# A change to a kernel

A Trainium2 kernel in raw Bass. Each change is traced through the code before it is run; then its result is given, and at the end why.

## The inputs

From the reference program:

~~~python
kernel_name = 'mk_adaln_ffn_d2_seqx_r4_42d1ac'
~~~

The reference program's inputs, by name, type and shape:

~~~text
x: float32 [16, 256, 256]
condB_zX: float32 [16]
condB_zY: float32 [16]
condB_zR: float32 [16]
itok_B_0_8: int32 [16]
L0_ffn_W_fc: float32 [1024, 256]
L0_ffn_b_fc: float32 [1024]
L0_ffn_A_fc: float32 [16, 256]
L0_ffn_B_fc: float32 [1024, 16]
L0_ffn_W_proj: float32 [256, 1024]
L0_ffn_b_proj: float32 [256]
L0_ffn_A_proj: float32 [16, 1024]
L0_ffn_B_proj: float32 [256, 16]
L1_cond_W1: float32 [10, 256, 64]
L1_cond_b1: float32 [10, 64]
L1_cond_W2: float32 [10, 64, 256]
L1_cond_b2: float32 [10, 256]
L1_cond_gamma: float32 [10, 256]
L1_cond_beta: float32 [10, 256]
L1_ffn_W_qkv: float32 [256, 768]
L1_ffn_b_qkv: float32 [768]
L1_ffn_W_gate: float32 [256, 8]
L1_ffn_b_gate: float32 [8]
L1_ffn_W_experts: float32 [8, 256, 256]
L1_ffn_b_experts: float32 [8, 256]
~~~

## The kernel

This version passes the check below. Parts that the changes do not touch are left out, as marked.

~~~python
from contextlib import ExitStack
import concourse.bass as bass
from concourse import mybir
ALU = mybir.AluOpType
ACT = mybir.ActivationFunctionType
AX = mybir.AxisListType
F32 = mybir.dt.float32
F32R = mybir.dt.float32r
BF16 = mybir.dt.bfloat16
I32 = mybir.dt.int32
P = 128
B, S, D = 16, 256, 256
F = 1024
H, HD = 16, 16
E = 8
# ... lines 16 to 18 left out
BT = 2
TOK = BT * S
STEPS = B // BT
NT = TOK // P
DC = D // P
FC = F // P
NH = BT * H
NG = NH // 4
VW = HD + 1
QMAX, QMIN = 127.0, -128.0
MAGIC = 1.5 * 2.0**23
LN_EPS = 1e-5
# ... lines 31 to 57 stand in the diff
    eng.wait_ge(sem, value)
def block_kernel(nc, a, out):
    scr = nc.dram_tensor("qk_parts", (2, 3, D, TOK), BF16, kind="Internal").ap()
    ctx = ExitStack()
    with ctx:
        top = [(nc.sbuf_base + 63) // 64 * 64]
        def sb(name, shape, dt=F32, at=None):
            n = 1
            for s in shape[1:]:
                n *= s
            n = (n * (2 if dt == BF16 else 4) + 63) // 64 * 64
            if at is None:
                at = top[0]
                top[0] += n
            t = nc.alloc_sbuf_tensor_at(name, shape, dt, offset=at)
            return t
# ... lines 74 to 77 left out
        def sem(name):
            return ctx.enter_context(nc.semaphore(name))
        ident = sb("ident", [P, P])
# ... lines 81 to 85 left out
        bex = sb("bex", [64, D], F32R)
        bias_cols = sb("bias_cols", [P, 12])
# ... lines 88 to 95 stand in the diff
        qk_parts = sb("qk_parts_sb", [P, 3, 4, TOK], BF16, at=h_at)
        qk_at = region(2 * H * TOK * 2)
        qs = sb("qs", [P, H, TOK], BF16, at=qk_at)
        ks = sb("ks", [P, H, TOK], BF16, at=qk_at + H * TOK * 2)
        act_h, act_l = sb("act_h", [P, DC, TOK], F32R), sb("act_l", [P, DC, TOK], F32R)
        x = sb("x", [P, NT, D + 2])
        u_at, d_at, t_at = region(4096), region(4096), region(4096)
        up = sb("up", [P, NT, D], at=u_at)
        wraw = sb("wraw", [P, 2, BT, D], at=u_at)
        y = sb("y", [P, NT, D], at=u_at)
        dn = sb("dn", [P, NT, D], at=d_at)
# ... lines 107 to 112 stand in the diff
        acc = sb("acc", [P, NT, D])
# ... lines 114 to 120 stand in the diff
        rden = sb("rden", [P, 2, 4, 1])
        nm = sb("nm", [P, 4, 2])
        bc = sb("bc", [P, BT, 3, D])
        w1_h, w1_l = sb("w1_h", [P, BT, DC, P], F32R), sb("w1_l", [P, BT, DC, P], F32R)
        w2_h, w2_l = sb("w2_h", [P, BT, D], F32R), sb("w2_l", [P, BT, D], F32R)
        b1c = sb("b1c", [P, BT])
        st = sb("st", [P, NT, 6])
        mv = sb("mv", [P, NT, 2])
        ve, rsd, rst = sb("ve", [P, NT]), sb("rsd", [P, NT]), sb("rst", [P, NT])
        lg, ge, gt, g2 = (sb(n, [P, NT, E]) for n in ("lg", "ge", "gt", "g2"))
        eq, s1, s2, cmb = (sb(n, [P, NT, E]) for n in ("eq", "s1", "s2", "cmb"))
# ... lines 132 to 144 left out
        b_fcn = sb("b_fcn", [P, FC, R], at=qk_at + 23616)
        b_pjn = sb("b_pjn", [P, DC, R], at=qk_at + 24128)
        bt_pj = sb("bt_pj", [R, D], at=qk_at + 24256)
        bias_rows = sb("bias_rows", [12, P], at=qk_at + 25600)
        bex_raw = sb("bex_raw", [64, D], at=qk_at + 26112)
# ... lines 150 to 160 stand in the diff
        bex_loaded = sem("bex_loaded")
        bex_zeroed = sem("bex_zeroed")
# ... lines 163 to 171 left out
        v_step = sem("v_step")
        p_step = sem("p_step")
# ... lines 174 to 179 stand in the diff
        h_ready = sem("h_ready")
        x1_ready = sem("x1_ready")
        xb2_ready = sem("xb2_ready")
        lang_loaded = sem("lang_loaded")
        lang_split = sem("lang_split")
# ... lines 185 to 191 stand in the diff
        parts_ready = sem("parts_ready")
        scr_written = sem("scr_written")
        qk_loaded = [sem(f"qk_loaded{b}") for b in range(BT)]
# ... lines 195 to 198 left out
        moe_added = sem("moe_added")
        gen_full = sem("gen_full")
        main_step = sem("main_step")
        att_step = sem("att_step")
        s_ready = sem("s_ready")
# ... lines 204 to 210 stand in the diff
        ot_used = sem("ot_used")
        att_added = sem("att_added")
        stored = sem("stored")
        settled = {n: sem(f"settled_{n}") for n in ("sp", "pool", "pe", "dve")}
        def settle(eng, name):
            eng.sem_inc(settled[name], 1)
        DONE = {}
        for c in range(DC):
            DONE[("CT", c)] = (at_ready, 3 * DC, c)
            DONE[("XT", c)] = (at_ready, 3 * DC, DC + c)
            DONE[("ZT", c)] = (at_ready, 3 * DC, 2 * DC + c)
        for f in range(FC):
            DONE[("FC", f)] = (g_ready, FC, f)
        for t in range(NT):
            DONE[("PJ", t)] = (x1_ready, NT, t)
# ... lines 226 to 234 stand in the diff
            eng.wait_ge(gen_full, k * NU + UNITS.index(unit) + 1)
# ... lines 236 to 243 stand in the diff
            sp.dma_start(wfc_n[:], a["L0_ffn_W_fc"].rearrange("(c p) d -> p c d", p=P)).then_inc(w_loaded, 16)
            sp.dma_start(a_fc[:], a["L0_ffn_A_fc"]).then_inc(lora_loaded, 16)
            sp.dma_start(b_fcn[:], a["L0_ffn_B_fc"].rearrange("(c p) r -> p c r", p=P)).then_inc(lora_loaded, 16)
            sp.dma_start(wpj_n[:], a["L0_ffn_W_proj"].rearrange("(c p) f -> p c f", p=P)).then_inc(w_loaded, 16)
            sp.dma_start(a_pj[:], a["L0_ffn_A_proj"]).then_inc(lora_loaded, 16)
            sp.dma_start(b_pjn[:], a["L0_ffn_B_proj"].rearrange("(c p) r -> p c r", p=P)).then_inc(lora_loaded, 16)
            sp.dma_start(bias_rows[0:8, :], a["L0_ffn_b_fc"].rearrange("(c p) -> c p", p=P)).then_inc(bias_loaded, 16)
            sp.dma_start(bias_rows[8:12, :], a["L1_ffn_b_qkv"][0:2 * D].rearrange("(c p) -> c p", p=P)).then_inc(bias_loaded, 16)
            for dst, src in ((bpj_bc[:], a["L0_ffn_b_proj"]), (bvg_bc[:, 0:D], a["L1_ffn_b_qkv"][2 * D:3 * D]),
                             (bvg_bc[:, D:D + E], a["L1_ffn_b_gate"])):
                sp.dma_start(dst, src.partition_broadcast(P)).then_inc(bias_loaded, 16)
            for i, n in enumerate(("condB_zX", "condB_zY", "condB_zR")):
                sp.dma_start(z_all[:, i, :], a[n].partition_broadcast(P)).then_inc(bias_loaded, 16)
            sp.dma_start(wqkv_n[:], a["L1_ffn_W_qkv"].rearrange("(c p) n -> p c n", p=P)).then_inc(rest_loaded, 16)
            sp.dma_start(wg_n[:], a["L1_ffn_W_gate"].rearrange("(c p) n -> p c n", p=P)).then_inc(rest_loaded, 16)
            for c in range(DC):
                sp.dma_start(wex_n[:, c], a["L1_ffn_W_experts"][:, c * P:(c + 1) * P, :].rearrange("e p f -> p e f"))\
                    .then_inc(rest_loaded, 16)
            sp.wait_ge(bex_zeroed, 1)
# ... lines 263 to 271 stand in the diff
                                         min_val=0, max_val=L - 1)
                    w1 = a["L1_cond_W1"][bass.ds(lang, 1)].rearrange("l (c p) a -> p (l c) a", p=P)
                    w2 = a["L1_cond_W2"][bass.ds(lang, 1)].rearrange("l a h -> (l a) h")
                    b1 = a["L1_cond_b1"][bass.ds(lang, 1)].rearrange("l a -> a l")
                    for half in range(2):
                        sp.dma_start(wraw[:, 0, b].rearrange("p (c m) -> p c m", c=DC)[:, :, half * A:(half + 1) * A], w1)\
                            .then_inc(lang_loaded, 16)
                        sp.dma_start(wraw[half * A:(half + 1) * A, 1, b], w2).then_inc(lang_loaded, 16)
                        with nc.allow_non_contiguous_dma(reason="one bias for each partition"):
                            sp.dma_start(b1c[half * A:(half + 1) * A, b:b + 1], b1).then_inc(lang_loaded, 16)
# ... lines 282 to 298 stand in the diff
                        for c in range(8):
                            sp.dma_start(dst[16 * c:16 * c + 16, :, b * S:(b + 1) * S],
# ... lines 301 to 312 stand in the diff
            nc.gpsimd.memset(ident[:], 0.0).then_inc(p_step, 1)
            nc.gpsimd.memset(bex_raw[:], 0.0).then_inc(bex_zeroed, 1)
            pool.wait_ge(p_step, 1)
            nc.gpsimd.affine_select(out=ident[:], in_=ident[:], compare_op=ALU.not_equal, fill=1.0, base=0,
# ... lines 317 to 319 left out
            nc.gpsimd.memset(val[:], 0.0).then_inc(p_step, 1)
            pool.wait_ge(p_step, 2)
            nc.gpsimd.memset(val[:, :, 0:H * VW].rearrange("p t (h w) -> p t h w", w=VW)[:, :, :, HD:VW], 1.0)
            nc.gpsimd.memset(cs[:].bitcast(F32), 0.0).then_inc(consts_made, 1)
            for i in range(2):
# ... lines 325 to 333 stand in the diff
                def link(ins):
                    n[0] += 1
                    ins.then_inc(p_step, 1)
                    pool.wait_ge(p_step, base + n[0])
                    settle(pool, "pool")
                wait(pool, x1_ready, k * NT)
# ... lines 340 to 344 left out
                wait(pool, at_ready, k * 3 * DC)
                settle(pool, "pool")
                for b in range(BT):
                    t0, t1 = 2 * b, 2 * b + 1
                    pool.dma_start(up[1:P, t0], xs[b, 0:P - 1]).then_inc(x_loaded, 16)
                    pool.dma_start(up[0:1, t0], xs[b, 1:2]).then_inc(x_loaded, 16)
                    pool.dma_start(up[:, t1], xs[b, P - 1:2 * P - 1]).then_inc(x_loaded, 16)
                    pool.dma_start(dn[:, t0], xs[b, 1:P + 1]).then_inc(x_loaded, 16)
                    pool.dma_start(dn[0:P - 1, t1], xs[b, P + 1:2 * P]).then_inc(x_loaded, 16)
                    pool.dma_start(dn[P - 1:P, t1], xs[b, 2 * P - 2:2 * P - 1]).then_inc(x_loaded, 16)
                nc.gpsimd.tensor_copy(z_cur[:], z_all[:, :, bass.ds(k * BT, BT)])
                pool.wait_ge(x_loaded, 16 * 14 * (k + 1))
                settle(pool, "pool")
# ... lines 358 to 392 stand in the diff
                main(k)
        @block.tensor
        def _(pe):
            def mm(o, l, r, start=True, stop=True):
                return pe.matmul(o, l, r, start=start, stop=stop)
# ... lines 398 to 404 left out
            def bank():
                wait(pe, setup_ev, job[0] - 7)
# ... lines 407 to 417 left out
            pe.wait_ge(bias_loaded, 16 * 8)
            o = bank()
            pe.transpose(o[:, 0:12], bias_rows[:], ident[0:12, 0:12]).then_inc(setup_pe, 1)
# ... lines 421 to 440 left out
            for f2 in range(FC // 2):
                o = bank()
                for i in range(2):
                    f = 2 * f2 + i
                    for c in range(DC):
                        ins = pe.transpose(o[:, i * D + c * P:i * D + (c + 1) * P],
                                           tq1[:, c * F + f * P:c * F + (f + 1) * P], ident[:])
                ins.then_inc(setup_pe, 1)
            pe.wait_ge(setup_ev, job[0])
            pe.wait_ge(wts_ready, 1)
# ... lines 451 to 466 stand in the diff
                    else:
                        pe.wait_ge(z_ready, (k + 1) * NT)
                        src = y
                    for t in range(NT):
                        ins = pe.transpose(o[:, t * P:(t + 1) * P], src[:, t, i * P:(i + 1) * P], ident[:])
                elif kind == "FC":
                    pe.wait_ge(at_ready, k * 3 * DC + DC)
# ... lines 474 to 476 left out
                elif kind == "PJ":
                    pe.wait_ge(h_ready, (k + 1) * FC)
# ... lines 479 to 482 left out
                elif kind == "A1":
                    pe.wait_ge(at_ready, k * 3 * DC + 2 * DC)
# ... lines 485 to 490 left out
                elif kind == "A2":
# ... lines 492 to 494 left out
                    ins = mm(o[:, 0:D], rs[:, tok], w2_l[:, i // 2], False, True)
                elif kind == "V":
                    pe.wait_ge(at_ready, (k + 1) * 3 * DC)
                    tok = slice(i * P, (i + 1) * P)
                    for c in range(DC):
# ... lines 500 to 505 stand in the diff
                elif kind == "CB":
                    pe.wait_ge(comb_ready, k + 1)
                    settle(pe, "pe")
                    for t in range(NT):
                        ins = pe.transpose(o[0:64, t * P:(t + 1) * P], cs[:, t].bitcast(F32), ident[:])
# ... lines 511 to 521 left out
            def scores(j, n):
# ... lines 523 to 536 stand in the diff
                                           prob[:, n % 2, qt, kt * P:(kt + 1) * P], ident[:])
                ins.then_inc(pt_full, 1)
# ... lines 539 to 575 stand in the diff
        def _(act):
            def hi(dst, src):
                nc.scalar.activation(dst, src, ACT.Copy).then_inc(hi_ready, 1)
# ... lines 579 to 583 left out
            for c in range(DC):
                for half in range(2):
                    act.wait_ge(setup_pe, 12 + 2 * c + half + 1)
                    hi(wfc_h[:, c, half * 512:(half + 1) * 512], banks[(12 + 2 * c + half) % 8][:])
            for f2 in range(FC // 2):
                act.wait_ge(setup_pe, 16 + f2 + 1)
                hi(wpj_h[:, 2 * f2:2 * f2 + 2], banks[(16 + f2) % 8][:].rearrange("p (f o) -> p f o", f=2))
# ... lines 591 to 597 stand in the diff
                    full(act, k, u)
                    wait(act, h_ready, k * FC + i - 1)
                    signal(nc.scalar.activation(gel[:, i % 2], psum(u)[:], ACT.Gelu, bias=bias_cols[:, i:i + 1]), u)
                elif kind == "A1":
                    full(act, k, u)
                    act.wait_ge(lang_loaded, 16 * 18 * (k + 1))
                    for b in range(BT):
                        tok = slice(b * S, (b + 1) * S)
                        ins = nc.scalar.activation(r1[:, tok], psum(u)[:, tok], ACT.Relu, bias=b1c[:, b:b + 1])
                    signal(ins, u)
# ... lines 608 to 615 stand in the diff
                elif kind == "CB":
                    full(act, k, u)
                    signal(nc.scalar.activation(cbt[:], psum(u)[0:64, :], ACT.Copy), u)
            def exps(j, n):
# ... lines 620 to 642 stand in the diff
        def _(dve):
            n0 = [0]
            def link0(ins):
                n0[0] += 1
                ins.then_inc(v_step, 1)
                dve.wait_ge(v_step, n0[0])
            for half in range(2):
                dve.wait_ge(setup_pe, half + 1)
                nc.vector.tensor_copy(bt_fc[:, half * 512:(half + 1) * 512], banks[half][0:R, :]).then_inc(setup_ev, 1)
            dve.wait_ge(setup_pe, 3)
            nc.vector.tensor_copy(bt_pj[:], banks[2][0:R, 0:D]).then_inc(setup_ev, 1)
            dve.wait_ge(setup_pe, 4)
# ... lines 655 to 660 stand in the diff
                                        apply_absolute_value=True).then_inc(amax_part, 1)
            def quantized(i, w, low_rank):
                dve.wait_ge(amax_all, i + 1)
                m = amax[:, 2 + i:3 + i]
                link0(nc.vector.tensor_scalar(m, m, 1.0 / QMAX, None, ALU.mult))
# ... lines 666 to 673 left out
                for jb in range(4):
                    b = 4 + 4 * i + jb
                    dve.wait_ge(setup_pe, b + 1)
                    dst = (tq2 if i == 0 else tq1)
                    ins = nc.vector.scalar_tensor_tensor(dst[:, jb * 512:(jb + 1) * 512], banks[b % 8][:], 2.0,
# ... lines 679 to 682 left out
            dve.sem_inc(eff_ready, 1)
            quantized(1, wpj_n, 1)
            dve.sem_inc(eff_ready, 1)
# ... lines 686 to 689 left out
            for jb in range(8):
                dve.wait_ge(hi_ready, 4 + jb + 1)
                o = banks[(12 + jb) % 8]
                if jb < 4:
                    c, half = divmod(jb, 2)
                    w = slice(half * 512, (half + 1) * 512)
                    ins = nc.vector.tensor_tensor(wfc_l[:, c, w], o[:], wfc_h[:, c, w].bitcast(F32), ALU.subtract)
                else:
                    f = 2 * (jb - 4)
                    ins = nc.vector.tensor_tensor(wpj_l[:, f:f + 2], o[:].rearrange("p (f o) -> p f o", f=2),
                                                  wpj_h[:, f:f + 2].bitcast(F32), ALU.subtract)
                ins.then_inc(setup_ev, 1)
            nc.vector.tensor_tensor(wex_l[:], wex_n[:], wex_h[:].bitcast(F32), ALU.subtract)
            dve.wait_ge(bex_loaded, 64)
            link0(nc.vector.tensor_copy(bex[:], bex_raw[:]))
            nc.vector.tensor_tensor(bex[32:64], bex_raw[32:64], bex[32:64].bitcast(F32), ALU.subtract)\
# ... lines 706 to 715 stand in the diff
                ins.then_inc(main_step, 1)
# ... lines 717 to 724 stand in the diff
                    dve.wait_ge(g_ready, k * FC + i + 1)
                    link(k, nc.vector.tensor_copy(hid_h[:, i], gel[:, i % 2]))
                    nc.vector.tensor_tensor(hid_l[:, i], gel[:, i % 2], hid_h[:, i].bitcast(F32), ALU.subtract)\
                        .then_inc(h_ready, 1)
                elif kind == "PJ":
# ... lines 730 to 732 left out
                elif kind == "A1":
                    dve.wait_ge(r1_ready, k + 1)
                    link(k, nc.vector.tensor_copy(rs[:], r1[:]))
                    nc.vector.tensor_tensor(rs[A:P], r1[A:P], rs[A:P].bitcast(F32), ALU.subtract).then_inc(rs_ready, 1)
# ... lines 737 to 744 left out
                elif kind == "V":
                    full(dve, k, u)
                    nc.vector.tensor_tensor(val[:, i, 0:H * VW].rearrange("p (h w) -> p h w", w=VW)[:, :, 0:HD],
                                            o[:, 0:D].rearrange("p (h d) -> p h d", d=HD),
                                            bvg_bc[:, 0:D].rearrange("p (h d) -> p h d", d=HD), ALU.add)
# ... lines 750 to 776 stand in the diff
                return v.unsqueeze(2).to_broadcast([P, NT, E])
            def gate_shift(k):
                dve.wait_ge(v_ready, (k + 1) * NT)
                link(k, nc.vector.tensor_reduce(gm[:], lg[:], AX.X, ALU.max))
                nc.vector.tensor_tensor(lg[:], lg[:], wide(gm[:]), ALU.subtract).then_inc(lg_ready, 1)
            def gate_top2(k):
                dve.wait_ge(ge_ready, k + 1)
                link(k, nc.vector.tensor_reduce(gm[:], ge[:], AX.X, ALU.add))
                link(k, nc.vector.reciprocal(gm[:], gm[:]))
                link(k, nc.vector.tensor_tensor(gt[:], ge[:], wide(gm[:]), ALU.mult))
                for g, s in ((gt, s1), (g2, s2)):
                    link(k, nc.vector.tensor_reduce(gm[:], g[:], AX.X, ALU.max))
                    link(k, nc.vector.tensor_tensor(eq[:], g[:], wide(gm[:]), ALU.is_equal))
                    link(k, nc.vector.tensor_tensor(eq[:], eq[:], rank_row[:].unsqueeze(1).to_broadcast([P, NT, E]),
                                                    ALU.mult))
                    link(k, nc.vector.tensor_reduce(gm[:], eq[:], AX.X, ALU.max))
                    link(k, nc.vector.tensor_tensor(s[:], eq[:], wide(gm[:]), ALU.is_equal))
                    if g is gt:
                        link(k, nc.vector.scalar_tensor_tensor(g2[:], s1[:], -2.0, gt[:], ALU.mult, ALU.add))
                link(k, nc.vector.tensor_tensor(s1[:], s1[:], s2[:], ALU.add))
                link(k, nc.vector.tensor_tensor(cmb[:], s1[:], gt[:], ALU.mult))
                nc.vector.tensor_copy(cs[:, :, 0:E], cmb[:])
                link(k, nc.vector.tensor_copy(cs[:, :, 32:32 + E], cmb[:]))
                nc.vector.tensor_tensor(cs[:, :, E:2 * E], cmb[:], cs[:, :, 0:E].bitcast(F32), ALU.subtract)
                nc.vector.tensor_tensor(cs[:, :, 32 + E:32 + 2 * E], cmb[:], cs[:, :, 0:E].bitcast(F32), ALU.subtract)\
                    .then_inc(comb_ready, 1)
            def split_languages(k):
                dve.wait_ge(lang_loaded, 16 * 18 * (k + 1))
                w1 = wraw[:, 0].rearrange("p b (c m) -> p b c m", c=DC)
                nc.vector.tensor_copy(w1_h[:], w1)
                link(k, nc.vector.tensor_copy(w2_h[:], wraw[:, 1]))
                nc.vector.tensor_tensor(w1_l[:], w1, w1_h[:].bitcast(F32), ALU.subtract)
                nc.vector.tensor_tensor(w2_l[:], wraw[:, 1], w2_h[:].bitcast(F32), ALU.subtract).then_inc(lang_split, 1)
            def normalize(k):
                link(k, nc.vector.tensor_scalar(ve[:], mv[:, :, 1], LN_EPS, None, ALU.add))
                link(k, nc.vector.tensor_scalar(rsd[:].bitcast(I32), ve[:].bitcast(I32), -0.5, RSQRT_SEED,
                                                ALU.mult, ALU.add))
                for _ in range(4):
                    link(k, nc.vector.scalar_tensor_tensor(rst[:], rsd[:], -0.5, rsd[:], ALU.mult, ALU.mult))
# ... lines 816 to 830 stand in the diff
                s[0] += 1
                ins.then_inc(att_step, 1)
                dve.wait_ge(att_step, j * A_STEP + s[0])
# ... lines 834 to 875 stand in the diff
        "L0_ffn_B_fc", "L0_ffn_W_proj", "L0_ffn_b_proj", "L0_ffn_A_proj", "L0_ffn_B_proj", "L1_cond_W1",
# ... lines 877 to 891 left out
~~~

## The check

Each version is built for the chip and then run in the instruction-level simulator with its race detector on. The run must end, and the outputs must be finite and agree with the reference within bounds. A version can fail by a data race, a semaphore race, a deadlock, NaN or inf, wrong values, a read of memory that it has not written, or a refusal by the build. The simulator fills memory that was never written with NaN and refuses most reads of bytes that still belong to an earlier tile.

## Change 1, to the kernel above

~~~diff
--- before.py
+++ after.py
@@ -31,27 +31,40 @@
 RSQRT_SEED = 1597463007.0
 Q_PART = (0, 0, 1, 1, 0, 2, 1, 2)
 K_PART = (0, 1, 0, 1, 2, 0, 2, 1)
-FFN_UNITS = [("CT", c) for c in range(DC)] + [("FC", f) for f in range(FC)]
-MID_UNITS = (
-    [("PJ", t) for t in range(NT)]
+FREE_WORK = [("W", 0), ("ST", 0), ("SPLIT", 0), ("LN", 0)]
+SLOTTED = (
+    [("W", 0), ("ST", 0)]
+    + [("CT", c) for c in range(DC)]
+    + [("FC", f) for f in range(FC)]
+    + [("PJ", t) for t in range(NT)]
     + [("XT", c) for c in range(DC)]
-    + [("A1", 0)]
+    + [("SPLIT", 0), ("A1", 0)]
     + [("A2", t) for t in range(NT)]
+    + [("LN", 0)]
     + [("ZT", c) for c in range(DC)]
+    + [("QK", m) for m in range(4)]
+    + [("V", t) for t in range(NT)]
 )
-END_UNITS = [("V", t) for t in range(NT)] + [("QK", m) for m in range(4)] + [("CB", 0)]
-for _t in range(NT):
-    END_UNITS += [("MB", _t)] + [("ME", 4 * _t + q) for q in range(4)]
-UNITS = FFN_UNITS + MID_UNITS + END_UNITS
+EXPERTS = [("ME", 0), ("ME", 1), ("ME", 2), ("CB", 0), ("ME", 3), ("MB", 0)]
+for _t in range(1, NT):
+    EXPERTS += [("ME", 4 * _t + q) for q in range(4)] + [("MB", _t)]
+UNITS = [u for u in SLOTTED + EXPERTS if u not in FREE_WORK]
 NU = len(UNITS)
-SLOT = {("CT", 0): 1, ("CT", 1): 1, ("PJ", 0): 5, ("PJ", 1): 8, ("PJ", 2): 11, ("PJ", 3): 14,
-        ("XT", 0): 17, ("XT", 1): 17, ("A1", 0): 19, ("A2", 0): 21, ("A2", 1): 21, ("A2", 2): 22,
-        ("A2", 3): 22, ("ZT", 0): 28, ("ZT", 1): 28}
-for _f in range(FC):
-    SLOT[("FC", _f)] = 3
-SPLIT_SLOT = 4
-LN_SLOT = 23
-NSLOT = NH + 3
+FIRST_SLOT = {"W": [0], "ST": [3], "CT": [4, 4], "FC": [6] * 8, "PJ": [8, 10, 12, 14], "XT": [15, 15],
+              "SPLIT": [15], "A1": [17], "A2": [18, 18, 19, 19], "LN": [19], "ZT": [24, 24],
+              "QK": [26, 28, 30, 32], "V": [35, 35, 36, 36]}
+SLOT = {(kind, i): n for kind, at in FIRST_SLOT.items() for i, n in enumerate(at)}
+NSLOT = NH + 5
+BANK = {}
+for _i, _u in enumerate(u for u in UNITS if u not in EXPERTS):
+    BANK[_u] = 6 + _i % 2
+for _i, _u in enumerate(EXPERTS):
+    BANK[_u] = (0, 1, 6, 7)[_i % 4]
+def before(u):
+    at = UNITS.index(u)
+    for i in range(at - 1, at - NU - 1, -1):
+        if BANK[UNITS[i]] == BANK[u]:
+            return UNITS[i], i < 0
 def wait(eng, sem, value):
     if isinstance(value, int) and value <= 0:
         return
@@ -88,8 +101,8 @@
         bpj_bc = sb("bpj_bc", [P, D])
         bvg_bc = sb("bvg_bc", [P, D + E])
         rank_row = sb("rank_row", [P, E])
-        z_all = sb("z_all", [P, 3, B])
-        z_cur = sb("z_cur", [P, 3, BT])
+        z_all = sb("z_all", [P, 4, B])
+        z_cur = sb("z_cur", [P, 4, BT])
         h_at = region(2 * FC * TOK * 4)
         hid_h = sb("hid_h", [P, FC, TOK], F32R, at=h_at)
         hid_l = sb("hid_l", [P, FC, TOK], F32R, at=h_at + FC * TOK * 4)
@@ -107,6 +120,7 @@
         xb2 = sb("xb2", [P, NT, D], at=d_at)
         lap = sb("lap", [P, NT, D], at=t_at)
         gel = sb("gel", [P, 2, TOK], at=t_at)
+        qf = sb("qf", [P, 2, TOK], at=t_at)
         r1 = sb("r1", [P, TOK], at=t_at)
         rs = sb("rs", [P, TOK], F32R, at=t_at + TOK * 4)
         x1 = sb("x1", [P, NT, D])
@@ -114,7 +128,6 @@
         val = sb("val", [P, NT, H * VW + 16])
         p_at, pts_at = region(4096), region(4096)
         prob = sb("prob", [P, 2, 2, S], at=p_at)
-        qf = sb("qf", [P, 2, TOK], at=p_at)
         pts = sb("pts", [P, 2, 2, S], at=pts_at)
         ovs = sb("ovs", [P, S])
         tmp = sb("tmp", [P, 2, 4, HD])
@@ -150,11 +163,11 @@
         bt_fc = sb("bt_fc", [R, F], at=p_at)
         a_pj = sb("a_pj", [R, F], at=pts_at)
         banks = [ctx.enter_context(nc.psum_tensor(f"bank{i}", [P, 512], F32)) for i in range(8)]
-        sc = banks[0:3]
-        pt = banks[3:5]
-        ov = banks[5]
-        gen = banks[6:8]
+        sc = banks[0:2]
+        pt = banks[2:4]
+        ov = banks[4:6]
         w_loaded = sem("w_loaded")
+        z_made = sem("z_made")
         lora_loaded = sem("lora_loaded")
         rest_loaded = sem("rest_loaded")
         bias_loaded = sem("bias_loaded")
@@ -174,6 +187,9 @@
         x_loaded = sem("x_loaded")
         c_ready = sem("c_ready")
         xb_ready = sem("xb_ready")
+        sums_ready = sem("sums_ready")
+        w_ready = sem("w_ready")
+        wx_ready = sem("wx_ready")
         ah_ready = sem("ah_ready")
         at_ready = sem("at_ready")
         g_ready = sem("g_ready")
@@ -185,7 +201,6 @@
         r1_ready = sem("r1_ready")
         rs_ready = sem("rs_ready")
         y_ready = sem("y_ready")
-        zn_ready = sem("zn_ready")
         z_ready = sem("z_ready")
         v_ready = sem("v_ready")
         qf_ready = sem("qf_ready")
@@ -204,7 +219,7 @@
         nm_ready = sem("nm_ready")
         p_ready = sem("p_ready")
         pt_full = sem("pt_full")
-        pts_ready = [sem(f"pts_ready{i}") for i in range(2)]
+        pts_ready = sem("pts_ready")
         pv_done = sem("pv_done")
         ovs_ready = sem("ovs_ready")
         ot_ready = sem("ot_ready")
@@ -226,9 +241,9 @@
             DONE[("A2", t)] = (y_ready, NT, t)
             DONE[("V", t)] = (v_ready, NT, t)
             DONE[("QK", t)] = (qf_ready, 4, t)
-            DONE[("MB", t)] = (moe_added, 5 * NT, 5 * t)
             for q in range(4):
-                DONE[("ME", 4 * t + q)] = (moe_added, 5 * NT, 5 * t + q + 1)
+                DONE[("ME", 4 * t + q)] = (moe_added, 5 * NT, 5 * t + q)
+            DONE[("MB", t)] = (moe_added, 5 * NT, 5 * t + 4)
         DONE[("A1", 0)] = (r1_ready, 1, 0)
         DONE[("CB", 0)] = (combt_ready, 1, 0)
         def full(eng, k, unit):
@@ -236,8 +251,8 @@
         def signal(ins, unit):
             ins.then_inc(DONE[unit][0], 1)
         def psum(unit):
-            return gen[UNITS.index(unit) % 2]
-        P_CREDIT, PT_CREDIT, PV_CREDIT = 3, 2, 2
+            return banks[BANK[unit]]
+        P_CREDIT, PT_CREDIT, PTS_CREDIT, PV_CREDIT, OT_CREDIT = 2, 2, 2, 2, 2
         block = ctx.enter_context(nc.Block())
         @block.sync
         def _(sp):
@@ -263,9 +278,7 @@
             for r in (0, 8, 32, 40):
                 sp.dma_start(bex_raw[r:r + E, :], a["L1_ffn_b_experts"]).then_inc(bex_loaded, 16)
             def languages(k):
-                sp.wait_ge(c_ready, k + 1)
-                settle(sp, "sp")
-                wait(sp, z_ready, k * NT)
+                sp.wait_ge(at_ready, k * 3 * DC + DC)
                 settle(sp, "sp")
                 for b in range(BT):
                     lang = sp.value_load(a["itok_B_0_8"].rearrange("(o n) -> o n", o=1)[:, bass.ds(k * BT + b, 1)],
@@ -282,17 +295,17 @@
                     for i, n in enumerate(("L1_cond_b2", "L1_cond_gamma", "L1_cond_beta")):
                         sp.dma_start(bc[:, b, i], a[n][bass.ds(lang, 1)].rearrange("l h -> (l h)").partition_broadcast(P))\
                             .then_inc(lang_loaded, 16)
-            def stores(j):
-                for b in range(BT):
-                    sp.wait_ge(att_added, j * NG + (b + 1) * NG // BT)
-                    settle(sp, "sp")
-                    sp.dma_start(out[bass.ds(j * BT + b, 1)].rearrange("b (t p) d -> p (b t) d", p=P),
-                                 acc[:, 2 * b:2 * b + 2]).then_inc(stored, 16)
-            def stack(k):
+            def store(j, b):
+                sp.wait_ge(att_added, j * NG + (b + 1) * NG // BT)
+                settle(sp, "sp")
+                sp.dma_start(out[bass.ds(j * BT + b, 1)].rearrange("b (t p) d -> p (b t) d", p=P),
+                             acc[:, 2 * b:2 * b + 2]).then_inc(stored, 16)
+            def write_parts(k):
                 for m in range(4):
                     sp.wait_ge(parts_ready, 4 * k + m + 1)
                     sp.dma_start(scr[m // 2, :, (m % 2) * P:(m % 2 + 1) * P, :].rearrange("s p t -> p s t"),
                                  qk_parts[:, :, m, :]).then_inc(scr_written, 16)
+            def read_parts(k):
                 sp.wait_ge(scr_written, 64 * (k + 1))
                 for b in range(BT):
                     for i, (dst, part) in enumerate(((qs, Q_PART), (ks, K_PART))):
@@ -301,12 +314,16 @@
                                          scr[i, part[c], :, b * S:(b + 1) * S].rearrange("(h d) t -> d h t", d=HD))\
                                 .then_inc(qk_loaded[b], 16)
             languages(0)
-            stack(0)
+            write_parts(0)
+            read_parts(0)
             with sp.Fori(1, STEPS) as k:
                 languages(k)
-                stores(k - 1)
-                stack(k)
-            stores(STEPS - 1)
+                store(k - 1, 0)
+                write_parts(k)
+                store(k - 1, 1)
+                read_parts(k)
+            store(STEPS - 1, 0)
+            store(STEPS - 1, 1)
             sp.wait_ge(stored, 16 * BT * STEPS)
         @block.gpsimd
         def _(pool):
@@ -325,9 +342,9 @@
                 pool.wait_ge(amax_part, i + 1)
                 nc.gpsimd.partition_all_reduce(amax[:, 2 + i:3 + i], amax[:, i:i + 1], P,
                                                bass.bass_isa.ReduceOp.max).then_inc(amax_all, 1)
-            pool.wait_ge(bias_loaded, 16 * 8)
+            pool.wait_ge(z_made, 1)
             xi = x[:, :, 1:D + 1]
-            N_STEP = 14
+            N_STEP = 1
             def main(k):
                 base = 2 + k * N_STEP
                 n = [0]
@@ -358,35 +375,16 @@
                 nc.gpsimd.tensor_copy(x[:, :, 0:1], x[:, :, 2:3])
                 link(nc.gpsimd.tensor_copy(x[:, :, D + 1:D + 2], x[:, :, D - 1:D]))
                 nc.gpsimd.tensor_tensor(dn[:], up[:], dn[:], ALU.add)
-                link(nc.gpsimd.tensor_tensor(lap[:], x[:, :, 0:D], x[:, :, 2:D + 2], ALU.add))
-                link(nc.gpsimd.tensor_scalar(up[:], xi, -2.0, None, ALU.mult))
-                nc.gpsimd.tensor_tensor(dn[:], dn[:], up[:], ALU.add)
-                link(nc.gpsimd.tensor_tensor(lap[:], lap[:], up[:], ALU.add))
-                for b in range(BT):
-                    ts = slice(2 * b, 2 * b + 2)
-                    nc.gpsimd.tensor_scalar(dn[:, ts], dn[:, ts], z_cur[:, 1, b:b + 1], None, ALU.mult)
-                    ins = nc.gpsimd.tensor_scalar(lap[:, ts], lap[:, ts], z_cur[:, 0, b:b + 1], None, ALU.mult)
-                link(ins)
-                link(nc.gpsimd.tensor_tensor(lap[:], lap[:], dn[:], ALU.add))
-                link(nc.gpsimd.tensor_scalar(dn[:], xi, -1.0, 1.0, ALU.mult, ALU.add))
-                link(nc.gpsimd.tensor_tensor(dn[:], dn[:], xi, ALU.mult))
-                for b in range(BT):
-                    ts = slice(2 * b, 2 * b + 2)
-                    ins = nc.gpsimd.tensor_scalar(dn[:, ts], dn[:, ts], z_cur[:, 2, b:b + 1], None, ALU.mult)
-                link(ins)
-                nc.gpsimd.tensor_tensor(dn[:], lap[:], dn[:], ALU.add).then_inc(c_ready, 1)
+                wait(pool, parts_ready, k * 4)
+                nc.gpsimd.tensor_tensor(lap[:], x[:, :, 0:D], x[:, :, 2:D + 2], ALU.add).then_inc(sums_ready, 1)
+                pool.wait_ge(w_ready, k + 1)
+                nc.gpsimd.tensor_tensor(up[:], up[:], xi, ALU.mult).then_inc(wx_ready, 1)
                 nc.gpsimd.tensor_tensor(xi, xi, bpj_bc[:].unsqueeze(1).to_broadcast([P, NT, D]), ALU.add)\
                     .then_inc(xb_ready, 1)
                 pool.wait_ge(lang_loaded, 16 * 18 * (k + 1))
                 for t in range(NT):
                     pool.wait_ge(x1_ready, k * NT + t + 1)
                     nc.gpsimd.tensor_tensor(xb2[:, t], x1[:, t], bc[:, t // 2, 0], ALU.add).then_inc(xb2_ready, 1)
-                for t in range(NT):
-                    pool.wait_ge(zn_ready, k * NT + t + 1)
-                    link(nc.gpsimd.tensor_tensor(y[:, t], y[:, t], bc[:, t // 2, 1], ALU.mult))
-                    nc.gpsimd.tensor_tensor(y[:, t], y[:, t], bc[:, t // 2, 2], ALU.add).then_inc(z_ready, 1)
-                while n[0] < N_STEP:
-                    link(nc.gpsimd.tensor_copy(z_cur[:, 0, 0:1], z_cur[:, 0, 0:1]))
                 assert n[0] == N_STEP, n[0]
             main(0)
             with pool.Fori(1, STEPS) as k:
@@ -451,16 +449,17 @@
             pe.sem_inc(pt_full, PT_CREDIT)
             pe.sem_inc(pv_done, PV_CREDIT)
             def unit(k, u):
+                if u in FREE_WORK:
+                    return
                 kind, i = u
-                at = UNITS.index(u)
-                prev = UNITS[at - 2]
-                s, n, place = DONE[prev]
-                wait(pe, s, (k if at >= 2 else k - 1) * n + place + 1)
+                prev, earlier = before(u)
+                done, n, place = DONE[prev]
+                wait(pe, done, (k - 1 if earlier else k) * n + place + 1)
                 o = psum(u)
                 if kind in ("CT", "XT", "ZT"):
                     if kind == "CT":
                         pe.wait_ge(c_ready, k + 1)
-                        src = dn
+                        src = up
                     elif kind == "XT":
                         pe.wait_ge(x1_ready, (k + 1) * NT)
                         src = x1
@@ -500,6 +499,7 @@
                         ins = mm3(o[:, 0:D + E], act_h[:, c, tok], act_l[:, c, tok], wvg_h[:, c], wvg_l[:, c],
                                   c == 0, c == DC - 1)
                 elif kind == "QK":
+                    pe.wait_ge(at_ready, (k + 1) * 3 * DC)
                     w = slice(i * P, (i + 1) * P)
                     for c in range(DC):
                         ins = mm3(o[:], wqk_h[:, c, w], wqk_l[:, c, w], act_h[:, c], act_l[:, c], c == 0, c == DC - 1)
@@ -523,14 +523,16 @@
                 b, h = divmod(n, H)
                 if h == 0:
                     pe.wait_ge(qk_loaded[b], 256 * (j + 1))
-                pe.wait_ge(p_ready, j * NH + n + 1 - 3 + P_CREDIT)
+                if n == 0:
+                    pe.wait_ge(moe_added, 5 * NT * (j + 1))
+                pe.wait_ge(p_ready, j * NH + n - 1 + P_CREDIT)
                 for qt in range(2):
                     q0 = b * S + qt * P
-                    ins = mm(sc[n % 3][:, qt * S:(qt + 1) * S], qs[:, h, q0:q0 + P], ks[:, h, b * S:(b + 1) * S])
+                    ins = mm(sc[n % 2][:, qt * S:(qt + 1) * S], qs[:, h, q0:q0 + P], ks[:, h, b * S:(b + 1) * S])
                 ins.then_inc(s_ready, 1)
             def turn(j, n):
                 pe.wait_ge(p_ready, j * NH + n + 1 + P_CREDIT)
-                pe.wait_ge(pts_ready[n % 2], j * NH // 2 + n // 2 + 1)
+                pe.wait_ge(pts_ready, j * NH + n - 1 + PTS_CREDIT)
                 for kt in range(2):
                     for qt in range(2):
                         ins = pe.transpose(pt[n % 2][:, kt * S + qt * P:kt * S + (qt + 1) * P],
@@ -539,37 +541,37 @@
             def values(j, n):
                 b, h = divmod(n, H)
                 g, q = divmod(n, 4)
-                pe.wait_ge(pts_ready[n % 2], j * NH // 2 + n // 2 + 2)
+                pe.wait_ge(pts_ready, j * NH + n + 1 + PTS_CREDIT)
                 if q == 0:
-                    pe.wait_ge(ot_used, j * NG + g + 1)
+                    pe.wait_ge(ot_used, j * NG + g - 1 + OT_CREDIT)
                 for kt in range(2):
-                    ins = mm(ov[32 * q:32 * q + 32, 0:S], val[:, 2 * b + kt, h * VW:h * VW + 32],
+                    ins = mm(ov[g % 2][32 * q:32 * q + 32, 0:S], val[:, 2 * b + kt, h * VW:h * VW + 32],
                              pts[:, n % 2, kt], kt == 0, kt == 1)
                 ins.then_inc(pv_done, 1)
             def turn_back(j, g):
                 pe.wait_ge(ovs_ready, j * NG + g + 1)
                 for qt in range(2):
-                    ins = pe.transpose(ov[:, S + qt * P:S + (qt + 1) * P], ovs[:, qt * P:(qt + 1) * P], ident[:])
+                    ins = pe.transpose(ov[g % 2][:, S + qt * P:S + (qt + 1) * P], ovs[:, qt * P:(qt + 1) * P], ident[:])
                 ins.then_inc(ot_ready, 1)
             def slots(k, j):
                 for n in range(NSLOT):
                     if n < NH:
                         scores(j, n)
+                    if 2 <= n < NH + 2:
+                        turn(j, n - 2)
+                    if 3 <= n < NH + 3:
+                        values(j, n - 3)
+                    if n >= 7 and n % 4 == 3:
+                        turn_back(j, (n - 7) // 4)
                     if k is not None:
-                        for u in FFN_UNITS + MID_UNITS:
+                        for u in SLOTTED:
                             if SLOT[u] == n:
                                 unit(k, u)
-                    if n >= 6 and (n - 3) % 4 == 3:
-                        turn_back(j, (n - 3) // 4)
-                    if 1 <= n <= NH:
-                        turn(j, n - 1)
-                    if 2 <= n <= NH + 1:
-                        values(j, n - 2)
-            for u in UNITS:
+            for u in SLOTTED + EXPERTS:
                 unit(0, u)
             with pe.Fori(1, STEPS) as k:
                 slots(k, k - 1)
-                for u in END_UNITS:
+                for u in EXPERTS:
                     unit(k, u)
             slots(None, STEPS - 1)
         @block.scalar
@@ -591,7 +593,13 @@
             act.sem_inc(p_ready, P_CREDIT)
             def unit(k, u):
                 kind, i = u
-                if kind in ("CT", "XT", "ZT"):
+                if kind == "W":
+                    act.wait_ge(sums_ready, k + 1)
+                    for b in range(BT):
+                        ins = nc.scalar.activation(up[:, 2 * b:2 * b + 2], x[:, 2 * b:2 * b + 2, 1:D + 1], ACT.Identity,
+                                                   scale=z_cur[:, 2, b:b + 1], bias=z_cur[:, 3, b:b + 1])
+                    ins.then_inc(w_ready, 1)
+                elif kind in ("CT", "XT", "ZT"):
                     full(act, k, u)
                     nc.scalar.activation(act_h[:, i], psum(u)[:], ACT.Copy).then_inc(ah_ready, 1)
                 elif kind == "FC":
@@ -608,8 +616,10 @@
                 elif kind == "QK":
                     full(act, k, u)
                     wait(act, parts_ready, 4 * k + i - 1)
-                    signal(nc.scalar.activation(qf[:, i % 2], psum(u)[:], ACT.Identity, bias=bias_cols[:, 8 + i:9 + i],
-                                                scale=0.25 if i < 2 else 1.0), u)
+                    for dst in (qk_parts[:, 0, i], qf[:, i % 2]):
+                        ins = nc.scalar.activation(dst, psum(u)[:], ACT.Identity, bias=bias_cols[:, 8 + i:9 + i],
+                                                   scale=0.25 if i < 2 else 1.0)
+                    signal(ins, u)
                 elif u == ("V", NT - 1):
                     act.wait_ge(lg_ready, k + 1)
                     nc.scalar.activation(ge[:], lg[:], ACT.Exp).then_inc(ge_ready, 1)
@@ -620,23 +630,31 @@
                 act.wait_ge(nm_ready, j * NH + n + 1)
                 act.wait_ge(pt_full, j * NH + n - 1 + PT_CREDIT)
                 for qt in range(2):
-                    ins = nc.scalar.activation(prob[:, n % 2, qt], sc[n % 3][:, qt * S:(qt + 1) * S], ACT.Exp,
+                    ins = nc.scalar.activation(prob[:, n % 2, qt], sc[n % 2][:, qt * S:(qt + 1) * S], ACT.Exp,
                                                bias=nm[:, n % 4, qt:qt + 1])
                 ins.then_inc(p_ready, 1)
+            def copy_turned(j, n):
+                act.wait_ge(pt_full, j * NH + n + 1 + PT_CREDIT)
+                act.wait_ge(pv_done, j * NH + n - 1 + PV_CREDIT)
+                nc.scalar.activation(pts[:, n % 2].rearrange("p a b -> p (a b)"), pt[n % 2][:], ACT.Copy)\
+                    .then_inc(pts_ready, 1)
             def slots(k, j):
                 for n in range(NSLOT):
+                    if 2 <= n < NH + 2:
+                        copy_turned(j, n - 2)
                     if n < NH:
                         exps(j, n)
                     if k is not None:
-                        for u in FFN_UNITS + MID_UNITS:
+                        for u in SLOTTED:
                             if SLOT[u] == n:
                                 unit(k, u)
             act.wait_ge(wts_ready, 1)
-            for u in UNITS:
+            act.sem_inc(pts_ready, PTS_CREDIT)
+            for u in SLOTTED + EXPERTS:
                 unit(0, u)
             with act.Fori(1, STEPS) as k:
                 slots(k, k - 1)
-                for u in END_UNITS:
+                for u in EXPERTS:
                     unit(k, u)
             slots(None, STEPS - 1)
         @block.vector
@@ -655,6 +673,9 @@
             nc.vector.tensor_copy(bias_cols[:], banks[3][:, 0:12]).then_inc(setup_ev, 1)
             dve.wait_ge(setup_ev, 4)
             link0(nc.vector.tensor_scalar(bias_cols[:, 8:10], bias_cols[:, 8:10], 0.25, None, ALU.mult))
+            link0(nc.vector.tensor_tensor(z_all[:, 3], z_all[:, 0], z_all[:, 1], ALU.add))
+            link0(nc.vector.scalar_tensor_tensor(z_all[:, 3], z_all[:, 3], -2.0, z_all[:, 2], ALU.mult, ALU.add))
+            nc.vector.tensor_scalar(z_all[:, 2], z_all[:, 2], -1.0, None, ALU.mult).then_inc(z_made, 1)
             dve.wait_ge(w_loaded, 32)
             for i, w in enumerate((wfc_n, wpj_n)):
                 nc.vector.tensor_reduce(amax[:, i:i + 1], w[:].rearrange("p c d -> p (c d)"), AX.X, ALU.max,
@@ -706,10 +727,8 @@
                 .then_inc(wts_ready, 1)
             dve.wait_ge(wts_ready, 1)
             dve.wait_ge(consts_made, 1)
-            for i in range(2):
-                dve.sem_inc(pts_ready[i], 1)
-            dve.sem_inc(ot_used, 1)
-            M_STEP = 78
+            dve.sem_inc(ot_used, OT_CREDIT)
+            M_STEP = 76
             m = [0]
             def link(k, ins):
                 m[0] += 1
@@ -717,8 +736,22 @@
                 dve.wait_ge(main_step, k * M_STEP + m[0])
             def unit(k, u):
                 kind, i = u
-                o = psum(u)
-                if kind in ("CT", "XT", "ZT"):
+                o = None if u in FREE_WORK else psum(u)
+                if kind == "ST":
+                    dve.wait_ge(wx_ready, k + 1)
+                    for c, src in enumerate((lap, dn)):
+                        for b in range(BT):
+                            ts = slice(2 * b, 2 * b + 2)
+                            ins = nc.vector.scalar_tensor_tensor(up[:, ts], src[:, ts], z_cur[:, c, b:b + 1], up[:, ts],
+                                                                 ALU.mult, ALU.add)
+                        if c == 0:
+                            link(k, ins)
+                    ins.then_inc(c_ready, 1)
+                elif kind == "SPLIT":
+                    split_languages(k)
+                elif kind == "LN":
+                    normalize(k)
+                elif kind in ("CT", "XT", "ZT"):
                     dve.wait_ge(ah_ready, DONE[u][1] * k + DONE[u][2] + 1)
                     signal(nc.vector.tensor_tensor(act_l[:, i], o[:], act_h[:, i].bitcast(F32), ALU.subtract), u)
                 elif kind == "FC":
@@ -750,27 +783,27 @@
                     signal(nc.vector.tensor_tensor(lg[:, i], o[:, D:D + E], bvg_bc[:, D:D + E], ALU.add), u)
                     if i == NT - 1:
                         gate_shift(k)
+                        gate_top2(k)
                 elif kind == "QK":
                     dve.wait_ge(qf_ready, 4 * k + i + 1)
                     q = qf[:, i % 2]
-                    link(k, nc.vector.tensor_copy(qk_parts[:, 0, i], q))
                     link(k, nc.vector.tensor_tensor(q, q, qk_parts[:, 0, i], ALU.subtract))
                     link(k, nc.vector.tensor_copy(qk_parts[:, 1, i], q))
                     nc.vector.tensor_tensor(qk_parts[:, 2, i], q, qk_parts[:, 1, i], ALU.subtract)\
                         .then_inc(parts_ready, 1)
-                    if i == 0:
-                        gate_top2(k)
                 elif kind == "MB":
                     full(dve, k, u)
-                    if i == 0:
-                        wait(dve, stored, 16 * BT * k)
-                    signal(nc.vector.tensor_tensor(acc[:, i], o[:, 0:D], x1[:, i], ALU.add), u)
+                    dve.wait_ge(moe_added, DONE[u][1] * k + DONE[u][2])
+                    signal(nc.vector.tensor_tensor(acc[:, i], o[:, 0:D], acc[:, i], ALU.add), u)
                 elif kind == "ME":
                     full(dve, k, u)
                     t, q = divmod(i, 4)
-                    dve.wait_ge(moe_added, DONE[u][1] * k + DONE[u][2])
-                    link(k, nc.vector.scalar_tensor_tensor(acc[:, t], o[:, 0:D], cmb[:, t, 2 * q:2 * q + 1], acc[:, t],
-                                                           ALU.mult, ALU.add))
+                    if q == 0 and t % 2 == 0:
+                        wait(dve, stored, 16 * (BT * (k - 1) + t // 2 + 1))
+                    if q > 0:
+                        dve.wait_ge(moe_added, DONE[u][1] * k + DONE[u][2])
+                    link(k, nc.vector.scalar_tensor_tensor(acc[:, t], o[:, 0:D], cmb[:, t, 2 * q:2 * q + 1],
+                                                           x1[:, t] if q == 0 else acc[:, t], ALU.mult, ALU.add))
                     signal(nc.vector.scalar_tensor_tensor(acc[:, t], o[:, D:2 * D], cmb[:, t, 2 * q + 1:2 * q + 2],
                                                           acc[:, t], ALU.mult, ALU.add), u)
             def wide(v):
@@ -816,15 +849,15 @@
                     link(k, nc.vector.tensor_tensor(rst[:], rst[:], ve[:], ALU.mult))
                     link(k, nc.vector.scalar_tensor_tensor(rsd[:], rst[:], 1.5, rsd[:], ALU.add, ALU.mult))
                 for t in range(NT):
-                    nc.vector.tensor_scalar(y[:, t], y[:, t], mv[:, t, 0:1], rsd[:, t:t + 1], ALU.subtract, ALU.mult)\
-                        .then_inc(zn_ready, 1)
+                    ins = nc.vector.scalar_tensor_tensor(y[:, t], y[:, t], mv[:, t, 0:1], bc[:, t // 2, 1],
+                                                         ALU.subtract, ALU.mult)
+                link(k, ins)
+                for t in range(NT):
+                    nc.vector.scalar_tensor_tensor(y[:, t], y[:, t], rsd[:, t:t + 1], bc[:, t // 2, 2],
+                                                   ALU.mult, ALU.add).then_inc(z_ready, 1)
             def main_units(k, us):
                 for u in us:
                     unit(k, u)
-                    if u == ("FC", FC - 1):
-                        split_languages(k)
-                    if u == ("A2", NT - 1):
-                        normalize(k)
             A_STEP = NG
             s = [0]
             def alink(j, ins):
@@ -834,42 +867,36 @@
             def slots(k, j):
                 s[0] = 0
                 for n in range(NSLOT):
-                    g = (n - 3) // 4
-                    back = n >= 6 and (n - 3) % 4 == 3
-                    if back:
+                    if n >= 7 and n % 4 == 3:
+                        g = (n - 7) // 4
                         dve.wait_ge(pv_done, j * NH + 4 * g + 4 + PV_CREDIT)
-                        nc.vector.tensor_copy(ovs[:], ov[:, 0:S]).then_inc(ovs_ready, 1)
+                        nc.vector.tensor_copy(ovs[:], ov[g % 2][:, 0:S]).then_inc(ovs_ready, 1)
                     if n < NH:
                         dve.wait_ge(s_ready, j * NH + n + 1)
-                        nc.vector.tensor_reduce(nm[:, n % 4], sc[n % 3][:].rearrange("p (q k) -> p q k", q=2), AX.X,
+                        nc.vector.tensor_reduce(nm[:, n % 4], sc[n % 2][:].rearrange("p (q k) -> p q k", q=2), AX.X,
                                                 ALU.max, negate=True).then_inc(nm_ready, 1)
-                    if k is not None:
-                        main_units(k, [u for u in FFN_UNITS + MID_UNITS if SLOT[u] == n])
-                    if back:
+                    if n >= 8 and n % 4 == 0:
+                        g = (n - 8) // 4
                         b, gb = divmod(g, NG // BT)
                         dve.wait_ge(ot_ready, j * NG + g + 1)
-                        o = ov[:, S:2 * S].rearrange("p (q h w) -> p q h w", q=2, h=4)
+                        o = ov[g % 2][:, S:2 * S].rearrange("p (q h w) -> p q h w", q=2, h=4)
                         alink(j, nc.vector.reciprocal(rden[:], o[:, :, :, HD:VW]))
                         nc.vector.tensor_tensor(tmp[:], o[:, :, :, 0:HD], rden[:].to_broadcast([P, 2, 4, HD]),
                                                 ALU.mult).then_inc(ot_used, 1)
-                        dve.wait_ge(ot_used, j * NG + g + 2)
+                        dve.wait_ge(ot_used, j * NG + g + 1 + OT_CREDIT)
                         dst = acc[:, 2 * b:2 * b + 2, gb * 4 * HD:(gb + 1) * 4 * HD]
                         nc.vector.tensor_tensor(dst, dst, tmp[:].rearrange("p q h w -> p q (h w)"), ALU.add)\
                             .then_inc(att_added, 1)
-                    if 1 <= n <= NH:
-                        i = n - 1
-                        dve.wait_ge(pt_full, j * NH + i + 1 + PT_CREDIT)
-                        dve.wait_ge(pv_done, j * NH + i - 1 + PV_CREDIT)
-                        nc.vector.tensor_copy(pts[:, i % 2].rearrange("p a b -> p (a b)"), pt[i % 2][:])\
-                            .then_inc(pts_ready[i % 2], 1)
+                    if k is not None:
+                        main_units(k, [u for u in SLOTTED if SLOT[u] == n])
             def done():
-                assert m[0] == M_STEP, m[0]
+                assert m[0] == M_STEP, f"{m[0]} steps"
                 m[0] = 0
-            main_units(0, UNITS)
+            main_units(0, SLOTTED + EXPERTS)
             done()
             with dve.Fori(1, STEPS) as k:
                 slots(k, k - 1)
-                main_units(k, END_UNITS)
+                main_units(k, EXPERTS)
                 done()
             slots(None, STEPS - 1)
 _INS = ["x", "condB_zX", "condB_zY", "condB_zR", "itok_B_0_8", "L0_ffn_W_fc", "L0_ffn_b_fc", "L0_ffn_A_fc",
~~~

### Trace

1. Hunks in order.
- Tables: new `SLOTTED`, `EXPERTS`, `SLOT`, `NSLOT = NH + 5`, `BANK`, `before`. `z_all` and `z_cur` grow to 4 rows. `qf` moves from `p_at` to `t_at`.
- PSUM: `sc` banks 0-1, `pt` 2-3, `ov` 4-5; units use 6-7 and experts 0, 1, 6, 7.
- Semaphores: `z_made`, `sums_ready`, `w_ready`, `wx_ready` added; `zn_ready` removed; `pts_ready` becomes single. `DONE` order changes for ME/MB, and credits change.
- SP: `languages` waits on CT only; `store(j, b)` is split around `write_parts` and `read_parts`.
- Pool: the stencil mostly leaves; `N_STEP = 1`.
- PE: bank waits through `before`, new slot order, two `ov` banks.
- ACT: the W unit, `copy_turned`, and QK writing `qk_parts[:, 0]`.
- DVE: `z_all` precompute, ST, SPLIT, LN, QK, MB/ME with new `stored` waits, `M_STEP = 76`, slots.

2. Banks. The slotted PSUM units number 2+8+4+2+1+4+2+4+4 = 31, so V3 (index 30) is in bank 6 and V2 in bank 7. `EXPERTS` has 21 entries; ME0 is in bank 0, ME1 in 1, ME2 in 6, CB in 7, and MB3 (index 20) in 0. `before(ME0)` wraps to MB3 of the previous trip, value (k-1)*20+19+1, which is 0 at k=0 and skipped. Can ME0 overwrite `sc[0]` still read by an exp? PE slot 33 ran `turn(j, 31)`, which waits for exp 31, so both banks are drained. In the other direction `scores` at n=0 waits `moe_added, 5 * NT * (j + 1)`. Closed.

3. Attention credits, with G = j*NH+n. `scores` waits `p_ready` ≥ G+1; with credit 2 that means exp G-2 is done, the earlier user of `sc[n % 2]`. `turn` waits `pts_ready` ≥ G+1, so copy G-2 is done. `copy_turned` waits `pv_done` ≥ G+1, so values G-2 are done. `values` waits copy G. `ot_used` ≥ j*NG+g+1 with credit 2 means group g-2 was read. `pts_ready` is raised only by ACT. All match the two-deep buffers.

4. Does a cycle exist? At slot 7, PE issues scores 7, turn 5, values 4, turn_back 0. Values 4 needs copy 4, first on ACT's slot 6. Turn_back 0 needs `ovs_ready`, which DVE raises at the head of slot 7 after `pv_done` for values 3 (PE slot 6). DVE takes the result in slot 8. The last turn_back is n=35, g=7, read at n=36 < 37. FC at slot 6 precedes PJ at 8; ST at 3 precedes CT at 4. W on ACT waits only for Pool work that depends on the previous trip. No cycle.

5. New stencil. Who writes `z_cur[:, 3]`? DVE fills `z_all[:, 3]`, with links between dependent operations, and raises `z_made`; Pool waits on it, then copies. DVE's read of `z_all` follows `setup_pe` ≥ 4, which PE raises after `bias_loaded` ≥ 128, all eight loads. ACT's W follows `sums_ready`, so Pool's read of `up` is complete. Pool's multiply follows `w_ready`, and ST follows `wx_ready`. Algebra: x*(-R*x + R-2X-2Y) + X*lap + Y*dn equals the old sum. The operands are SBUF tensors and [P,1] scalars, legal there. Closed.

6. Aliases. `qf` and `lap` share `t_at`: Pool waits `parts_ready, k * 4` before writing `lap`, and the fourth increment sits on the last reader of `qf`. `rs` is read by A2 matmuls; the QK output follows them on PE, and the skill's TensorE page says matmuls complete in program order. `qk_parts[:, 0, i]` lies over `hid_h`, whose PJ readers are also before QK on PE. In the reverse direction, hid writes follow `scores(k-1, 0)`, which waited on `qk_loaded` and hence `scr_written`. Closed.

7. Early QK and V. `write_parts(k)` could overwrite `scr` before it is read: QK is at slot 26 and up, after scores 16 waited for `qk_loaded[1]`. `read_parts(k)` overwrites `qs`/`ks`: it needs QK 3 at slot 32, after scores 31. `val` is written from slot 35, after values 31 at slot 34. `wraw` lands after CT, when `up` has been transposed; `bc` readers of the earlier trip precede its ZT. Closed.

8. Counts. `M_STEP`: four QK copy links go, one ST and one LN link come: 78-4+2 = 76. Pool's printed links total one; lines 340-344 are left out, so no further claim is made. `moe_added`: ME q at 5t+q, MB at 5t+4, matching `EXPERTS`. `gate_top2` after `gate_shift` waits for ACT's `ge_ready`, whose `lg_ready` is already raised. Fine.

9. The `stored` wait. Before: `wait(dve, stored, 16 * BT * k)`, the total of all stores issued so far. After: at q == 0 and even t, `wait(dve, stored, 16 * (BT * (k - 1) + t // 2 + 1))`. At k=1, ME0 waits for 16 and ME8 for 32. Both `store(0, 0)` and `store(0, 1)` do `.then_inc(stored, 16)`.
- Can both be in flight at the wait for 16? SP issues `store(0, 0)` at `att_added` ≥ 4 and `store(0, 1)` at `att_added` ≥ 8. Between them `write_parts(1)` waits only on `parts_ready`; nothing waits on `stored`.
- DVE raises the eighth `att_added` in slot 36, then runs V2, V3 and the gate, and reaches ME0. SP may have issued the second store by then, and nothing orders its increments after DVE's wait.
- The skill's DMA page says a DMA's 16 is made of separate per-engine completions, that completion is not FIFO per issuing engine, and that two DMAs in flight on one semaphore can meet the first threshold with the second's counts. It asks for one semaphore per slot in flight.

10. Does another edge prove that store 0 landed? `read_parts` stands behind `store(0, 1)` on SP, and before ME0 DVE waits for nothing that follows it; V, gate and ME do not depend on SP's stores. So the wait for 16 can be met by a mix while `store(0, 0)` still reads `acc[:, 0:2]`, which ME0 then overwrites. The ambiguity is in the semaphore first, the possible overwrite second. The wait at t=2 takes the full total and is sound.

11. Do other shared DMA semaphores have partial waits? `x_loaded` waits 14 of 14 per trip, `lang_loaded` 18 of 18, `scr_written` 64 of 64, and `qk_loaded` is split per b. The partial wait on `stored` is the only one among these.

12. Forecast: banks, credits, aliases and counts close, and trip 0 skips the `stored` wait. At k=1 the threshold of 16 can be met by increments of either store, with no order between the second store and the wait. A detector that goes by order reports a semaphore race. The remaining doubt is that store 0 normally lands long before, so a timing-only view would pass.

Verdict before the run: it fails with a semaphore race (chance of passing: 17 in 100).

### Result

The version failed with a semaphore race.

~~~text
SemaphoreRace: DVE (I-4408) waits for semaphore $160 stored >= 16, which can be met by SP (I-370) (incremented it to 16) and also by SP (I-399) (incremented it to 32): on hardware the wait may pass after either.
~~~

## Trying a fix

Steps 9 and 10 found this fault: DVE's I-4408 waits for `stored` >= 16, while SP's I-370 and I-399, the stores for `b` 0 and 1, both raise $160. A repair can give each half of `acc` its own count, keeping the early wait for half 0.

~~~diff
--- before.py
+++ after.py
@@ -226,5 +226,5 @@
         ot_used = sem("ot_used")
         att_added = sem("att_added")
-        stored = sem("stored")
+        stored = [sem(f"stored{b}") for b in range(BT)]
         settled = {n: sem(f"settled_{n}") for n in ("sp", "pool", "pe", "dve")}
         def settle(eng, name):
@@ -300,5 +300,5 @@
                 settle(sp, "sp")
                 sp.dma_start(out[bass.ds(j * BT + b, 1)].rearrange("b (t p) d -> p (b t) d", p=P),
-                             acc[:, 2 * b:2 * b + 2]).then_inc(stored, 16)
+                             acc[:, 2 * b:2 * b + 2]).then_inc(stored[b], 16)
             def write_parts(k):
                 for m in range(4):
@@ -325,5 +325,6 @@
             store(STEPS - 1, 0)
             store(STEPS - 1, 1)
-            sp.wait_ge(stored, 16 * BT * STEPS)
+            for b in range(BT):
+                sp.wait_ge(stored[b], 16 * STEPS)
         @block.gpsimd
         def _(pool):
@@ -800,5 +801,5 @@
                     t, q = divmod(i, 4)
                     if q == 0 and t % 2 == 0:
-                        wait(dve, stored, 16 * (BT * (k - 1) + t // 2 + 1))
+                        wait(dve, stored[t // 2], 16 * k)
                     if q > 0:
                         dve.wait_ge(moe_added, DONE[u][1] * k + DONE[u][2])
~~~

Each `stored[b]` gets 16 per trip, so 16 * k at ME0 or ME8 needs every increment issued so far. The next store of that half follows a later `att_added`, hence the wait. Trip 0 still skips it, and SP ends on both totals of 16 * STEPS. One more semaphore is used. The main risk is a second fault that the early stop hid; steps 3 to 8 and 11 hold and make it small. Chance of passing: 88 in 100.

The patched version passed the check.

The patched version passed, so the simulator's race detector accepts one semaphore for each half of `acc`; it was not run on a chip. The patch cures the fault: 16 * k on `stored[t // 2]` is the full total of that half's stores at the wait. It adds no order beyond what is needed and keeps the separate waits at ME0 and ME8, at the price of one more semaphore. Step 11 names no other partial wait, and the printed lines show none to mend.

## Why change 1 failed

The Trainium skill's DMA page gives the deciding rule: with two DMAs in flight on one semaphore, completions of the later one can fill the threshold meant for the earlier. Before the change, `wait(dve, stored, 16 * BT * k)` took the total, which the increments reach only when every store issued so far has completed.

By the DMA page a chip could be harmed: ME0 could overwrite `acc[:, 0]` while the first store still reads it (not run).

The trace in hindsight. The forecast was right. Step 9 decided it, from the threshold 16, the two stores and the missing wait between them; step 10 rightly found that no other edge proves the first store landed. Step 8 left Pool's link count partly on left-out lines and said so. The result settles the doubt in step 12: the checker goes by order, not by likely timing. The patched version, which alters only `stored`, bears out the closings in steps 2 to 8 as far as the simulator's check goes.

To carry over. When a wait on a DMA semaphore asks for less than the total of all DMAs that may have been issued on it, check that the increments it does not count are ordered after the wait or after the increments it counts. If they are ordered after neither, add such an order, wait for the total, or give each buffer that can be in flight its own semaphore.
